# Four-layer graph neural network forward pass on 4096 nodes

A Trainium2 kernel in raw Bass, and a series of changes to it. Each change is traced through the code, then its result is given.

The kernel runs four graph layers over 4096 nodes with 128 features, taking 16 strips of 256 nodes per pass; `ring` unrolls two strips at each end and loops over pairs between. The sync queue moves strips between DRAM and `STG`, `F1R`, `XIN`, `ST32` and `ST16`, while the vector engine writes FP8 edge masks or adjacency copies into `GH`. The tensor engine accumulates 32 neighbour blocks per half strip into PSUM banks, the scalar engine copies these into `EV`, and the vector engine joins the high and low parts in `T4` and forms the next features. Named semaphores counted per strip order the engines against each other, and `Steps` counters order instructions within one engine.

## The inputs

The reference program's inputs, by name, type and shape:

~~~text
x: float32 [4096, 128]
adj: float32 [4096, 4096]
L0_gnn_h0: float32 [4096, 128]
L0_gnn_a: float32 [256, 1]
L0_gnn_temp: float32 [5]
L1_gnn_W_proj: float32 [128, 128]
L1_gnn_b_proj: float32 [128]
L1_gnn_W_gcn: float32 [128, 128]
L1_gnn_b_gcn: float32 [128]
L2_gnn_x2: float32 [4096, 128]
L2_gnn_eps1: float32 [1]
L2_gnn_eps2: float32 [1]
L2_gnn_W1: float32 [3, 128, 128]
L2_gnn_b1: float32 [3, 128]
L2_gnn_W2: float32 [3, 128, 128]
L2_gnn_b2: float32 [3, 128]
L2_gnn_Wm: float32 [128, 256]
L2_gnn_bm: float32 [128]
L3_gnn_input2: float32 [4096, 128]
L3_gnn_a1: float32 [128, 1]
L3_gnn_a2: float32 [128, 1]
~~~

## The kernel

This version passes the check below. Parts that the changes do not touch are left out, as marked.

~~~python
import numpy as np
import concourse.bass as bass
from concourse import mybir
from concourse.alu_op_type import AluOpType as ALU
ACT = mybir.ActivationFunctionType
AX = mybir.AxisListType
F32, F16, BF16 = mybir.dt.float32, mybir.dt.float16, mybir.dt.bfloat16
I32, U8, FP8 = mybir.dt.int32, mybir.dt.uint8, mybir.dt.float8e4
N = 4096
D = 128
T = N // D
SW = 256
S = N // SW
SB = T * SW
RH = 264
RW = 2 * RH
CH = 4
CB = SB // CH
FP8_ONE = 0x38
EXP_BITS = 0x7F800000
LO = 4096.0
VS = 2.0 ** 15
HS = 2.0 ** 11
FS = 2.0 ** 10
TH = 1e-6
LEAK = 0.2
EPS = 1e-5
TOPK = 350
DENOM_MIN = 2.0 ** -22
SEMAPHORES = """
# ... lines 31 to 43 left out
    def __init__(self, eng, sem):
        self.eng, self.sem, self.start, self.n, self.per = eng, sem, 0, 0, None
    def begin(self, strip):
        self.start = 0 if isinstance(strip, int) and strip == 0 else strip * self.per
        self.n = 0
    def end(self):
        if self.per is None:
            self.per = self.n
        assert self.per == self.n
    def did(self, ins):
        ins.then_inc(self.sem, 1)
        self.n += 1
    def sync(self):
        self.eng.wait_ge(self.sem, self.start + self.n)
    def do(self, ins):
        self.did(ins)
        self.sync()
def build(nc, x, adj, h0, a0, temp, w_proj, b_proj, w_gcn, b_gcn, x2, eps1, eps2,
# ... lines 62 to 64 left out
    with ctx:
        def sb(name, shape, dt=F32):
            return ctx.enter_context(nc.sbuf_tensor(name, shape, dt))
        def sem(name):
            return ctx.enter_context(nc.semaphore(name))
        def dram(name, shape, dt=F32):
            return nc.dram_tensor(name, shape, dt)
        AT = sb("AT", [128, S * SB], U8)
        GH = sb("GH", [128, 2, 2, SB], U8)
        R = sb("R", [128, T * RW], F16)
        STG = sb("STG", [128, 4, 512])
        F1R = sb("F1R", [128, 2, SW])
        XIN = sb("XIN", [128, 3, 2, D])
        EV = sb("EV", [128, 2 * RW])
        T4 = sb("T4", [128, 4, D])
        WA = sb("WA", [128, 2, D])
        WB = sb("WB", [128, 2, D])
        ST16 = sb("ST16", [128, 2, RW], F16)
        ST32 = sb("ST32", [128, 2, D])
        WP = sb("WP", [128, D])
        WG = sb("WG", [128, D])
        IDF = sb("IDF", [128, D])
        IDB = sb("IDB", [128, D], BF16)
        TBL = sb("TBL", [128, S, 2, 8])
        CUR = sb("CUR", [128, 2, 8])
        RT = sb("RT", [128, S, 2, 4])
        RTC = sb("RTC", [128, 2, 4])
        DEN = sb("DEN", [128, 2, T])
        DEG = sb("DEG", [128, T])
        F1 = sb("F1", [128, T])
        F2N = sb("F2N", [128, 2, T])
        COL = sb("COL", [128, 48])
        SM = sb("SM", [128, 64])
        MV = sb("MV", [128, 2, 8])
        CO = sb("CO", [128, 6])
        def col(i):
            return COL[:, i:i + 1]
# ... lines 102 to 105 left out
        NW = 12
        GHf = GH[:].bitcast(FP8)
        GH16 = GH[:].bitcast(mybir.dt.uint16)
        GHI = GH[:].bitcast(I32)
# ... lines 110 to 113 left out
        LT = slots[:, 1, 512:512 + 24 * T].rearrange("p (k t) -> p k t", t=T)
# ... lines 115 to 120 left out
        HT = STG[:, 0, 0:SW]
        H2T = STG[:, 1, 0:SW]
        NETS = GH[:, 0, 1, :].bitcast(F32).rearrange("p (l n) -> p l n", n=512)
        ROWS = GH[:, 1, 1, 0:4 * 3 * D].bitcast(F32).rearrange("p (k d) -> p k d", d=D)
        BG, BM, A1R = ROWS[:, 0, :], ROWS[:, 1, :], ROWS[:, 2, :]
        FT = T4[0:T, 0, :]
        F1T = T4[:, 0, 0:T]
        XT = EV[:, 0:6 * T].rearrange("p (k t) -> p k t", t=T)
# ... lines 129 to 133 left out
        ps = [ctx.enter_context(nc.psum_tensor(f"ps{b}", [128, 512], F32)) for b in range(8)]
# ... lines 135 to 144 left out
        BCAST = lambda ap1, n=D: ap1.unsqueeze(2).broadcast_to([128, ap1.shape[1], n])
        def ring(eng, body):
            for s in (0, 1):
                body(s, s, 0)
            with eng.Fori(1, S // 2 - 1) as k:
                body(k * 2, 0, k)
                body(k * 2 + 1, 1, k)
            for s in (S - 2, S - 1):
                body(s, s % 2, S // 2 - 1)
# ... lines 154 to 156 left out
        def _(sp):
            ld = lambda dst, src, s: sp.dma_start(dst, src).then_inc(sm(s), 16)
            ld(PX, tile_rows(x), "x_in")
            a0c = a0.rearrange("(k d) o -> k (d o)", k=2)
# ... lines 161 to 208 left out
            def load_f1(k, s, par, g):
                if g is not None:
                    sp.wait_ge(sm("masks_ready"), g)
                ld(F1R[:, par, :], f1row(k)[bass.ds(s * SW, SW)].partition_broadcast(128), f"f1_in{par}")
            load_f1(0, 0, 0, None)
            load_f1(0, 1, 1, None)
            def l0a(s, par, k):
                def early():
                    load_f1(0, (s + 2) if not (isinstance(s, int) and s >= S - 2) else s + 2 - S, par, 4 * (s + 1))
                def late():
                    if not first(s):
                        store_a(s - 1)
                        sp.wait_ge(sm("feat_ready"), s)
                    ld(XIN[:, 0, :, :], h_d[:, bass.ds(s * 2, 2), :], "xin_a")
                if last(s):
                    early(), late()
                else:
                    load_strip_rows(s + 1, {7: early, 11: late})
            def store_a(s):
                sp.wait_ge(sm("feat_ready"), s + 1)
                ld(feat_d[:, bass.ds(s * 2, 2), :], ST32[:], "feat_stored")
                sp.wait_ge(sm("rb_ready"), s + 1)
                ld(rb_d[:, bass.ds(s * 2, 2), :], ST16[:], "rb_stored")
            ring(sp, l0a)
            store_a(S - 1)
            def load_R(src, width, stored, count, used, usedn, name):
                sp.wait_ge(sm(stored), count)
                sp.wait_ge(sm(used), usedn)
                dst = R[:, 0:T * width].rearrange("p (t c) -> p t c", c=width)
                for c in range(4):
                    ld(dst[:, 8 * c:8 * c + 8, :], src[:, 8 * c:8 * c + 8, :], name + str(c))
# ... lines 240 to 243 left out
            def l0b(s, par, k):
                if not first(s):
                    sp.wait_ge(sm("xin_free_b"), s)
                ld(XIN[:, 0, :, :], xt[:, bass.ds(s * 2, 2), :], "xin_b")
                ld(XIN[:, 1, :, :], feat_d[:, bass.ds(s * 2, 2), :], "xin_b")
                ld(XIN[:, 2, :, :], h0t[:, bass.ds(s * 2, 2), :], "xin_b")
                if not (isinstance(s, int) and s >= S - 2):
                    load_f1(0, s + 2, par, 4 * S + 4 * (s + 1))
                if not first(s):
                    store_b(s - 1)
            def store_b(s):
                sp.wait_ge(sm("x1_ready"), s + 1)
                ld(x1_d[:, bass.ds(s * 2, 2), :], ST32[:], "x1_stored")
                sp.wait_ge(sm("r1_ready"), s + 1)
                ld(r1_d[:, bass.ds(s * 2, 2), 0:256], ST16[:, :, 0:256], "r1_stored")
# ... lines 259 to 270 left out
            def l1(s, par, k):
                if not first(s):
                    sp.wait_ge(sm("xb_ready"), s)
                ld(XIN[:, 0, :, :], x1_d[:, bass.ds(s * 2, 2), :], "xin_1")
                if not first(s):
                    store_1(s - 1)
            def store_1(s):
                sp.wait_ge(sm("xb_ready"), s + 1)
                ld(xb_d[:, bass.ds(s * 2, 2), :], ST32[:], "xb_stored")
                sp.wait_ge(sm("ay_ready"), s + 1)
                ld(ay_d[:, bass.ds(s * 2, 2), :], WB[:], "ay_stored")
                sp.wait_ge(sm("r2_ready"), s + 1)
                ld(r2_d[:, bass.ds(s * 2, 2), 0:256], ST16[:, :, 0:256], "r2_stored")
            ring(sp, l1)
# ... lines 285 to 289 left out
            def l2(s, par, k):
                if not first(s):
                    sp.wait_ge(sm("xin_free_2"), s)
                ld(XIN[:, 0, :, :], xb_d[:, bass.ds(s * 2, 2), :], "xin_2")
                if not first(s):
                    store_2(s - 1)
            def store_2(s):
                sp.wait_ge(sm("xc_ready"), s + 1)
                ld(xc_d[:, bass.ds(s * 2, 2), :], ST32[:], "xc_stored")
# ... lines 299 to 308 left out
            def l3(s, par, k):
                if not first(s):
                    sp.wait_ge(sm("xin_free_3"), s)
                ld(XIN[:, 0, :, :], xc_d[:, bass.ds(s * 2, 2), :], "xin_3")
                ld(XIN[:, 1, :, :], ay_d[:, bass.ds(s * 2, 2), :], "xin_3")
                if not (isinstance(s, int) and s >= S - 2):
                    load_f1(1, s + 2, par, 8 * S + 4 * (s + 1))
                if not first(s):
                    store_3(s - 1)
            ot = tile_rows(out)
            def store_3(s):
                sp.wait_ge(sm("out_ready"), s + 1)
                ld(ot[:, bass.ds(s * 2, 2), :], ST32[:], "out_stored")
            ring(sp, l3)
            store_3(S - 1)
            sp.wait_ge(sm("out_stored"), 16 * S)
        @block.gpsimd
        def _(pool):
            g = Steps(pool, sm("g_pro"))
            g.did(pool.memset(IDF[:], 0.0))
            g.did(pool.memset(IDB[:], 0.0))
            g.sync()
            for m in (IDF, IDB):
                g.did(pool.affine_select(out=m[:], in_=m[:], compare_op=ALU.not_equal, fill=1.0, base=0,
                                         pattern=[[-1, D]], channel_multiplier=1))
            for k in range(3):
                for q in range(2):
                    g.did(pool.memset(CO[:, 3 * q + k:3 * q + k + 1], 1.0 / VS / LO ** k))
            g.did(pool.memset(LT[:, 0, :], -0.5))
            g.did(pool.memset(COL[:, ONE:ONE + 1], 1.0))
            g.did(pool.memset(ST16[:], 0.0))
            g.did(pool.memset(COL[:, MH:MH + 1], -0.5))
            for w in (0, RH):
                g.did(pool.memset(R3[:, :, w + 262:w + 263], 1.0))
                g.did(pool.memset(R3[:, :, w + 263:w + 264], 0.0))
            g.did(pool.memset(X16[:, :, :, 6:7], 1.0))
            g.did(pool.memset(X16[:, :, :, 7:8], 0.0))
            g.sync()
            pool.nop().then_inc(sm("consts_made"), 1)
            pool.wait_ge(sm("var_made"), 1)
            pool.tensor_tensor(LT[:, 2, :], LT[:, 1, :], LT[:, 0, :], ALU.pow).then_inc(sm("rstd_made"), 1)
            pool.wait_ge(sm("maxima_made"), 1)
            pool.partition_all_reduce(COL[:, 0:5], SM[:, 0:5], 128, bass.bass_isa.ReduceOp.max).then_inc(sm("maxima_all"), 1)
            def rstd(phase):
                def body(s, par, k):
                    pool.wait_ge(sm("var_" + phase), s + 1)
                    pool.tensor_tensor(MV[:, :, 3], MV[:, :, 2], col(MH).broadcast_to([128, 2]),
                                       ALU.pow).then_inc(sm("rstd_" + phase), 1)
                with pool.Fori(0, S) as s:
                    body(s, 0, 0)
            rstd("b")
# ... lines 360 to 362 left out
        def _(dve):
            v = Steps(dve, sm("v_pro"))
            ts, tt, stt, red = dve.tensor_scalar, dve.tensor_tensor, dve.scalar_tensor_tensor, dve.tensor_reduce
            lt = lambda k: LT[:, k, :]
            dve.wait_ge(sm("consts_made"), 1)
            dve.wait_ge(sm("x_in"), 16)
            v.do(red(lt(3), PX, AX.X, ALU.add))
            v.do(ts(lt(3), lt(3), 1.0 / D, None, ALU.mult))
            v.do(tt(PT, PX, BCAST(lt(3)), ALU.subtract))
            v.do(tt(PU, PT, PT, ALU.mult))
            v.do(red(lt(1), PU, AX.X, ALU.add))
            ts(lt(1), lt(1), 1.0 / D, EPS, ALU.mult, ALU.add).then_inc(sm("var_made"), 1)
            dve.wait_ge(sm("rstd_made"), 1)
            stt(PH, PT, 0.0, BCAST(lt(2)), ALU.max, ALU.mult).then_inc(sm("h_made"), 1)
            dve.wait_ge(sm("h_made"), 1)
            vec = lambda k: A3[:, k, :].unsqueeze(1).broadcast_to([128, T, D])
            dve.wait_ge(sm("vec_in"), 48)
            v.do(tt(PU, PH, vec(0), ALU.mult))
# ... lines 381 to 390 left out
            v.did(red(SM[:, 1:2], lt(5), AX.X, ALU.max))
            v.did(red(SM[:, 2:3], PY, AX.XY, ALU.max, apply_absolute_value=True))
            v.did(red(SM[:, 3:4], PX2, AX.XY, ALU.max, apply_absolute_value=True))
            v.do(red(SM[:, 4:5], WG[:], AX.X, ALU.max, apply_absolute_value=True))
            v.do(ts(SM[:, 4:5], SM[:, 4:5], float(D), None, ALU.mult))
            dve.engine_nop().then_inc(sm("maxima_made"), 1)
            dve.wait_ge(sm("f1_ps"), 1)
            dve.tensor_copy(FT, ps[7][0:T, 0:D]).then_inc(sm("f1t_made"), 1)
            dve.wait_ge(sm("maxima_all"), 1)
            v.do(ts(SM[:, 8:11], COL[:, AMY:AMG + 1], 1e-30, None, ALU.max))
# ... lines 401 to 419 left out
            def factors(u, up):
                v.did(dve.tensor_copy(TBLt[:, :, 0], u))
                v.did(tt(TBLt[:, :, 1], u, u, ALU.mult))
                v.did(dve.tensor_copy(TBLt[:, :, 2], up))
                v.did(tt(TBLt[:, :, 3], up, up, ALU.mult))
# ... lines 425 to 428 left out
            def extras(va, vb, dst):
                VV, RR = LT[:, 20:24, :], slots[:, 1, 3584:3584 + 4 * T].rearrange("p (k t) -> p k t", t=T)
# ... lines 431 to 470 left out
            for j, (src, scale, hi, lo) in enumerate(jobs):
                if j < 4:
                    tt(PT, src, BCAST(scale), ALU.mult).then_inc(sm("scaled_made"), 1)
                else:
                    ts(PT, src, scale, None, ALU.mult).then_inc(sm("scaled_made"), 1)
# ... lines 476 to 478 left out
                v.sync()
                stt(lo, hi, -LO, PU, ALU.mult, ALU.add).then_inc(sm("job_done"), 1)
                dve.wait_ge(sm("job_done"), j + 1)
            m = Steps(dve, sm("v_mask"))
            def masks(layer, s, par, k, chunks):
                q = s + layer * S
                mk = F2N[:, 0 if layer < 2 else 1, :]
                for ch in chunks:
                    if ch == 0:
                        dve.wait_ge(sm(f"f1_in{par}"), (k + layer * (S // 2) + 1) * 16)
                        if layer == 0 and not (isinstance(s, int) and s < 2):
                            dve.wait_ge(sm("prod_a"), 2 * (s - 1))
                        if layer == 1 and isinstance(s, int) and s < 2:
                            dve.wait_ge(sm("prod_a"), 2 * (S + s - 1))
                        elif layer == 1:
                            dve.wait_ge(sm("prod_b"), 2 * (s - 1))
                        if layer == 2 and not (isinstance(s, int) and s < 2):
                            dve.wait_ge(sm("prod_3"), 2 * (s - 1))
                    if layer == 0:
                        dve.wait_ge(sm("at_ready"), s * 8 + (2 * ch + 2))
                    for jb in range(8 * ch, 8 * ch + 8):
                        last_ = ts(GH[:, par, 0, jb * SW:(jb + 1) * SW], F1R[:, par, :], mk[:, jb:jb + 1],
                                   float(FP8_ONE), ALU.is_gt, ALU.mult)
                    last_.then_inc(sm("v_mask"), 1)
# ... lines 503 to 508 left out
            def softmax_sums(w, s, layer):
                w.do(dve.tensor_copy(CUR[:], TBL[:, bass.ds(s, 1), :, :].rearrange("p o i w -> p (o i) w")))
                w.do(tt(SM[:, 0:24].rearrange("p (q k) -> p q k", k=6), EVq[:, :, 256:262],
                        CO[:].unsqueeze(1).broadcast_to([128, 4, 6]), ALU.mult))
                w.do(red(SM[:, 24:32], SM[:, 0:24].rearrange("p (q k) -> p q k", k=3), AX.X, ALU.add))
                w.do(tt(SM[:, 32:40].rearrange("p (i w) -> p i w", i=2), SM[:, 24:32].rearrange("p (i w) -> p i w", i=2),
                        CUR[:, :, 0:4], ALU.mult))
                four = SM[:, 32:40].rearrange("p (i g w) -> p i g w", i=2, g=2)
                dq = SM[:, 40:44].rearrange("p (i w) -> p i w", i=2)
                w.do(tt(dq, four[:, :, 0, :], four[:, :, 1, :], ALU.add))
                w.did(dve.tensor_copy(DEN[:, layer, bass.ds(s * 2, 2)], dq[:, :, 0]))
                w.do(dve.reciprocal(SM[:, 44:46], dq[:, :, 0]))
                return dq, SM[:, 44:46]
            def combine(w, s, ev, name):
                stt(T4[:], ev[:, :, 128:256], 1.0 / LO, ev[:, :, 0:128], ALU.mult, ALU.add).then_inc(sm(name), 1)
                w.sync()
                dve.wait_ge(sm(name), s + 1)
            wa = Steps(dve, sm("v_a"))
            def filter_1(s):
                wa.begin(s)
                dve.wait_ge(sm("ev_a"), s * 2 + 2)
                dq, rd = softmax_sums(wa, s, 0)
                wa.do(tt(SM[:, 46:48], dq[:, :, 1], rd, ALU.mult))
                wa.do(stt(RTC[:, :, 2], SM[:, 46:48], 0.5, rd, ALU.mult, ALU.mult))
                wa.did(stt(RTC[:, :, 0:2], CUR[:, :, 0:4:2], 1.0 / HS, BCAST(rd, 2), ALU.mult, ALU.mult))
                wa.do(ts(RTC[:, :, 3], RTC[:, :, 2], -1.0, col(OMC2), ALU.mult, ALU.add))
                wa.did(dve.tensor_copy(RT[:, bass.ds(s, 1), :, :].rearrange("p o i w -> p (o i) w"), RTC[:]))
                combine(wa, s, EVq, "ev_free_a")
                dve.wait_ge(sm("xin_a"), s * 16 + 16)
                for it in range(2):
                    wa.did(ts(WA[:, it, :], T4[:, 2 * it + 1, :], RTC[:, it, 1:2], None, ALU.mult))
                wa.sync()
                for it in range(2):
                    wa.did(stt(WA[:, it, :], T4[:, 2 * it, :], RTC[:, it, 0:1], WA[:, it, :], ALU.mult, ALU.add))
                wa.sync()
                for it in range(2):
                    wa.did(stt(WA[:, it, :], XIN[:, 0, it, :], RTC[:, it, 3:4], WA[:, it, :], ALU.mult, ALU.add))
                wa.sync()
                wa.do(ts(WB[:], WA[:], TH, -TH, ALU.min, ALU.max))
                if not first(s):
                    dve.wait_ge(sm("feat_stored"), s * 16)
                tt(ST32[:], WA[:], WB[:], ALU.subtract).then_inc(sm("feat_ready"), 1)
            def filter_2(s):
                dve.wait_ge(sm("hi_a"), s + 1)
                stt(ST16q[:, :, 128:256], ST16q[:, :, 0:128], -LO, T4[:], ALU.mult, ALU.add).then_inc(sm("rb_ready"), 1)
                wa.end()
            masks(0, 0, 0, 0, range(CH))
            def l0a(s, par, k):
                if first(s):
                    masks(0, 1, 1, 0, range(CH))
                    return
                filter_1(s - 1)
                nxt = (1, 0, 0, 0) if last(s) else (0, s + 1, 1 - par, k if par == 0 else k + 1)
                masks(*nxt, range(0, 1))
                filter_2(s - 1)
                masks(*nxt, range(1, CH))
            ring(dve, l0a)
            filter_1(S - 1)
            filter_2(S - 1)
            t0 = RTt[:, :, 2]
            v.did(ts(t0, t0, c(1), col(C1C0), ALU.mult, ALU.add))
            dve.wait_ge(sm("rb_ready"), S)
            v.sync()
            v.do(ts(F1T, t0, col(NC3), c(1), ALU.mult, ALU.add))
            for i in range(2):
                v.did(stt(RTt[:, :, i], RTt[:, :, i], HS / FS, F1T, ALU.mult, ALU.mult))
            v.sync()
            wb = Steps(dve, sm("v_b"))
            dve.wait_ge(sm("feat_stored"), 16 * S)
            def normalise(w, src, phase):
                for it in range(2):
                    w.did(dve.bn_stats(SM[:, 48 + 6 * it:54 + 6 * it], src[:, it, :]))
                w.sync()
                dve.memset(MV[:, :, 5:6], 0.0)
                for it in range(2):
                    w.did(dve.bn_aggr(MV[:, it, 0:2], SM[:, 48 + 6 * it:54 + 6 * it]))
                w.sync()
                ts(MV[:, :, 2], MV[:, :, 1], EPS, None, ALU.add).then_inc(sm("var_" + phase), 1)
            def normalise_2(s, phase):
                dve.wait_ge(sm("rstd_" + phase), s + 1)
                stt(MV[:, :, 4], MV[:, :, 0], -1.0, MV[:, :, 3], ALU.mult, ALU.mult).then_inc(sm("norm_" + phase), 1)
            def feed_1(s):
                wb.begin(s)
                wb.do(dve.tensor_copy(RTC[:], RT[:, bass.ds(s, 1), :, :].rearrange("p o i w -> p (o i) w")))
                dve.wait_ge(sm("ev_b"), s * 2 + 2)
                if not first(s):
                    dve.wait_ge(sm("r1_ready"), s)
                combine(wb, s, EVq, "ev_free_b")
                dve.wait_ge(sm("xin_b"), s * 48 + 48)
                wb.do(stt(WA[:], XIN[:, 2, :, :], col(K2), XIN[:, 0, :, :], ALU.mult, ALU.add))
                for it in range(2):
                    ins = stt(WA[:, it, :], XIN[:, 1, it, :], RTC[:, it, 2:3], WA[:, it, :], ALU.mult, ALU.add)
                ins.then_inc(sm("xin_free_b"), 1)
                dve.wait_ge(sm("xin_free_b"), s + 1)
                for it in range(2):
                    wb.did(stt(WA[:, it, :], T4[:, 2 * it, :], RTC[:, it, 0:1], WA[:, it, :], ALU.mult, ALU.add))
                wb.sync()
                if not first(s):
                    dve.wait_ge(sm("x1_stored"), s * 16)
                for it in range(2):
                    ins = stt(ST32[:, it, :], T4[:, 2 * it + 1, :], RTC[:, it, 1:2], WA[:, it, :], ALU.mult, ALU.add)
                ins.then_inc(sm("x1_ready"), 1)
                dve.wait_ge(sm("x1_ready"), s + 1)
                normalise(wb, ST32, "b")
            def feed_2(s):
                dve.wait_ge(sm("hi_b"), s + 1)
                stt(ST16[:, :, 128:256], ST16[:, :, 0:128], -LO, T4[:, 0:2, :], ALU.mult, ALU.add)\
                    .then_inc(sm("r1_ready"), 1)
                wb.end()
            def l0b(s, par, k):
                nxt = None if last(s) else (1, s + 1, 1 - par, k if par == 0 else k + 1)
                if first(s):
                    masks(*nxt, range(CH))
                    return
                feed_1(s - 1)
                if nxt:
                    masks(*nxt, range(0, 1))
                normalise_2(s - 1, "b")
                if nxt:
                    masks(*nxt, range(1, CH))
                feed_2(s - 1)
# ... lines 630 to 633 left out
            def copy_strip(phase, s, par):
                if not (isinstance(s, int) and s < 2):
                    dve.wait_ge(sm("prod_" + phase), 2 * (s - 1))
                at = AT[:, bass.ds(s * SB, SB)].bitcast(mybir.dt.uint16)
                dve.tensor_copy(GH16[:, par, 0, :], at).then_inc(sm("copy_" + phase), 1)
            dve.wait_ge(sm("prod_b"), 2 * S)
            copy_strip("1", 0, 0)
            for b in range(2):
                dve.wait_ge(sm("w8_ps"), b + 1)
                dve.tensor_copy(W8T[:, 4 * b:4 * b + 4, :], ps[6 + b][:].rearrange("p (b d) -> p b d", d=D))\
                    .then_inc(sm("w8t_ready"), 1)
            w1s = Steps(dve, sm("v_1"))
            dve.wait_ge(sm("x1_stored"), 16 * S)
            dve.wait_ge(sm("rows3_in"), 48)
            two = lambda r: r.unsqueeze(1).broadcast_to([128, 2, D])
            def prune(s):
                w1s.begin(s)
                dve.wait_ge(sm("ev_1"), s * 2 + 2)
                if not first(s):
                    dve.wait_ge(sm("r2_ready"), s)
                combine(w1s, s, EV5, "ev_free_1")
                w1s.do(stt(WA[:], T4[:, 0:4:2, :], col(CG), two(BG), ALU.mult, ALU.add))
                dve.wait_ge(sm("xin_1"), s * 16 + 16)
                if not first(s):
                    dve.wait_ge(sm("xb_stored"), s * 16)
                stt(ST32[:], WA[:], 0.0, XIN[:, 0, :, :], ALU.max, ALU.add).then_inc(sm("xb_ready"), 1)
                dve.wait_ge(sm("xb_ready"), s + 1)
                if not first(s):
                    dve.wait_ge(sm("ay_stored"), s * 16)
                ts(WB[:], T4[:, 1:4:2, :], col(CSY), None, ALU.mult).then_inc(sm("ay_ready"), 1)
                normalise(w1s, ST32, "1")
                normalise_2(s, "1")
                dve.wait_ge(sm("hi_1"), s + 1)
                stt(ST16[:, :, 128:256], ST16[:, :, 0:128], -LO, T4[:, 2:4, :], ALU.mult, ALU.add)\
                    .then_inc(sm("r2_ready"), 1)
                w1s.end()
            def l1(s, par, k):
                if not last(s):
                    copy_strip("1", s + 1, 1 - par)
                if not first(s):
                    prune(s - 1)
# ... lines 675 to 680 left out
            def merge(s):
# ... lines 682 to 684 left out
                dve.wait_ge(sm("net_ps0"), s + 1)
                dve.tensor_copy(NETS[:, 0, :], ps[4][:]).then_inc(sm("net_sb0"), 1)
                dve.wait_ge(sm("xin_2"), s * 16 + 16)
                tt(WA[:], XIN[:, 0, :, :], two(BM), ALU.add).then_inc(sm("xin_free_2"), 1)
# ... lines 689 to 691 left out
                dve.wait_ge(sm("net_ps4"), s + 1)
                tt(ST32[:], WA[:], ps[7][:, 0:SW].rearrange("p (i d) -> p i d", d=D), ALU.add).then_inc(sm("xc_ready"), 1)
                dve.wait_ge(sm("xc_ready"), s + 1)
                normalise(w2s, ST32, "2")
# ... lines 696 to 700 left out
            def l2(s, par, k):
                if not last(s):
                    copy_strip("2", s + 1, 1 - par)
                if not first(s):
                    merge(s - 1)
# ... lines 706 to 714 left out
            dve.wait_ge(sm("f1_ps"), 2)
            dve.tensor_copy(FT, ps[7][0:T, 0:D]).then_inc(sm("f1t_made"), 1)
            dve.engine_nop().then_inc(sm("u3_wanted"), 1)
            dve.wait_ge(sm("u3_made"), 1)
# ... lines 719 to 745 left out
            def l3(s, par, k):
                nxt = None if last(s) else (2, s + 1, 1 - par, k if par == 0 else k + 1)
                if not first(s):
                    attend(s - 1)
                if nxt:
                    masks(*nxt, range(CH))
# ... lines 752 to 754 left out
        def _(act):
            A = act.activation
            ap = Steps(act, sm("a_pro"))
            act.wait_ge(sm("w_in"), 16 * NW)
            act.wait_ge(sm("consts_made"), 1)
            ap.did(A(COL[:, E5:E5 + 5], COL[:, C0:C0 + 5], ACT.Exp, scale=-1.0))
            ap.do(A(col(TG), col(ONE), ACT.Tanh))
# ... lines 762 to 769 left out
            def keep_transposed(s, r):
                if isinstance(s, int) and s == 2 and r == 0:
                    for name, n in (("h_stored", 16), ("r3_stored", 64), ("r2x_stored", 16), ("r1y_stored", 16)):
                        act.wait_ge(sm(name), n)
                act.wait_ge(sm("rows_used"), s * 16 + (2 * r + 2))
                cp, it = r // 2, r % 2
                dst = AT[:, bass.ds(s * SB, SB)].rearrange("p (j i) -> p j i", i=SW)[:, 8 * cp:8 * cp + 8, it * D:(it + 1) * D]
                A(dst, ps[r % 2][:].bitcast(BF16).rearrange("p (j i) -> p j i", i=D), ACT.Copy, scale=float(FP8_ONE))\
                    .then_inc(sm("at_ready"), 1)
            def evacuate(phase, s, it, banks, width):
                act.wait_ge(sm("prod_" + phase), s * 2 + (it + 1))
                if it == 0 and not first(s):
                    act.wait_ge(sm("ev_free_" + phase), s)
                elif it == 0 and phase != "a":
                    act.wait_ge(sm("ev_free_" + {"b": "a", "1": "b", "2": "1", "3": "2"}[phase]), S)
                for n, b in enumerate(banks):
                    ins = A(EV[:, (it * len(banks) + n) * width:(it * len(banks) + n + 1) * width], ps[b][:, 0:width], ACT.Copy)
                ins.then_inc(sm("ev_" + phase), 1)
            for r in range(8):
                keep_transposed(0, r)
            def split_feat(s):
                act.wait_ge(sm("feat_ready"), s + 1)
                if not first(s):
                    act.wait_ge(sm("rb_stored"), s * 16)
                for it in range(2):
                    for g in range(2):
                        A(ST16[:, it, g * RH:g * RH + D], ST32[:, it, :], ACT.Copy, scale=CUR[:, it, 4 + g:5 + g])
                        ins = A(T4[:, 2 * it + g, :], ST32[:, it, :], ACT.Copy, scale=CUR[:, it, 6 + g:7 + g])
                ins.then_inc(sm("hi_a"), 1)
# ... lines 799 to 814 left out
            def project(s):
# ... lines 816 to 820 left out
                act.wait_ge(sm("ht_ps"), s + 1)
                A(HT, ps[0][:, 0:SW], ACT.Copy).then_inc(sm("ht_sb"), 1)
                act.wait_ge(sm("pj_ps"), s + 1)
                A(H2T, ps[1][:, 0:SW], ACT.Tanh, bias=col(BP)).then_inc(sm("h2_sb"), 1)
                act.wait_ge(sm("g_ps"), s + 1)
                ab.do(A(WB[:], ps[6][:, 0:SW].rearrange("p (i d) -> p i d", d=D), ACT.Copy, scale=col(SG)))
# ... lines 827 to 832 left out
            def l0b(s, par, k):
                if not first(s):
                    evacuate("b", s - 1, 1, (4, 5), RH)
                    project(s - 1)
                evacuate("b", s, 0, (2, 3), RH)
# ... lines 838 to 842 left out
            def split_1(s):
                a1s.begin(s)
                act.wait_ge(sm("norm_1"), s + 1)
                for it in range(2):
                    a1s.did(A(T4[:, it, :], ST32[:, it, :], ACT.Relu, bias=MV[:, it, 4:5], scale=MV[:, it, 3:4]))
                a1s.sync()
                if not first(s):
                    act.wait_ge(sm("r2_stored"), s * 16)
                A(ST16[:, :, 0:D], T4[:, 0:2, :], ACT.Copy, scale=HS)
                A(T4[:, 2:4, :], T4[:, 0:2, :], ACT.Copy, scale=HS * LO).then_inc(sm("hi_1"), 1)
                a1s.end()
            def l1(s, par, k):
                if not first(s):
                    evacuate("1", s - 1, 1, (2 * (1 - par) + 1,), 512)
                    split_1(s - 1)
                evacuate("1", s, 0, (2 * par,), 512)
# ... lines 859 to 862 left out
            def nets(s):
                for l in range(3):
                    act.wait_ge(sm(f"net_ps{l + 1}"), s + 1)
                    for j in range(2):
                        ins = A(NETS[:, l + 1, j * SW:(j + 1) * SW], ps[5 + l % 2][:, j * SW:(j + 1) * SW], ACT.Relu,
                          bias=col(B6 + 3 * j + l), scale=(col(AX1 + j) if l == 0 else 1.0))
                    ins.then_inc(sm(f"net_sb{l + 1}"), 1)
                act.wait_ge(sm("norm_2"), s + 1)
                for it in range(2):
                    ins = A(WB[:, it, :], ST32[:, it, :], ACT.Relu, bias=MV[:, it, 4:5], scale=MV[:, it, 3:4])
                ins.then_inc(sm("hb_2"), 1)
            def l2(s, par, k):
                if not first(s):
                    evacuate("2", s - 1, 1, (2 * (1 - par) + 1,), 512)
                    nets(s - 1)
                evacuate("2", s, 0, (2 * par,), 512)
# ... lines 879 to 883 left out
            def l3(s, par, k):
                if not first(s):
                    evacuate("3", s - 1, 1, (4, 5), RH)
                evacuate("3", s, 0, (2, 3), RH)
            ring(act, l3)
            evacuate("3", S - 1, 1, (4, 5), RH)
        @block.tensor
        def _(pe):
            def transpose_pair(s, r):
                cp, it = r // 2, r % 2
                if not (isinstance(s, int) and s == 0 and r < 2):
                    pe.wait_ge(sm("at_ready"), s * 8 + (r - 1))
                for cc in range(2):
                    q = cp * 4 + it * 2 + cc
                    pe.wait_ge(sm(f"rows_in{q % 4}"), s * 64 + 16 * (q // 4 + 1))
                    rows = STG[:, q % 4, :].bitcast(BF16).rearrange("p (c two) -> p c two", two=2)
                    for b in range(4):
                        o = (cc * 4 + b) * D
                        ins = pe.transpose(ps[r % 2][:].bitcast(BF16)[:, o:o + D], rows[:, b * D:(b + 1) * D, 1], IDB[:])
                    ins.then_inc(sm("rows_used"), 1)
            def gate(s, bank, fresh):
                if not isinstance(s, int):
                    pe.matmul(ps[bank][:, 511:512], IDB[:], IDB[:, 0:1], start=fresh, stop=True, skip_group_check=True)
            def two_halves(phase, q0, s, par, r_ready, hooks):
                for u in range(16):
                    if u in hooks:
                        hooks[u]()
                    it, c8 = u // 8, u % 8
                    if c8 == 0 and not first(s):
                        pe.wait_ge(sm("ev_" + phase), s * 2 + (it - 1))
                    if it == 0 and c8 % 2 == 0:
                        pe.wait_ge(sm("masks_ready"), (s + q0) * 4 + (c8 // 2 + 1))
                        if first(s):
                            r_ready(c8 // 2)
                    if c8 == 0 or (it == 0 and c8 % 2 == 0):
                        gate(s, 2 + 2 * it, c8 == 0)
                    for jb in range(4 * c8, 4 * c8 + 4):
                        for g in range(2):
                            b = 2 + 2 * it + g
                            o = jb * SW + it * D
                            ins = pe.matmul(ps[b][:, 0:RH], GHf[:, par, g, o:o + D], R3[:, jb, g * RH:(g + 1) * RH],
                                            start=jb == 0, stop=jb == T - 1, skip_group_check=True)
                    if c8 == 7:
                        ins.then_inc(sm("prod_" + phase), 1)
            pe.wait_ge(sm("consts_made"), 1)
            for r in range(2):
                transpose_pair(0, r)
            pe.wait_ge(sm("f1_done"), 1)
            pe.transpose(ps[7][0:T, 0:D], F1[:], IDF[:]).then_inc(sm("f1_ps"), 1)
            for r in range(2, 8):
                transpose_pair(0, r)
            def l0a(s, par, k):
                hooks = {} if last(s) else {2 * r: (lambda r=r: transpose_pair(s + 1, r)) for r in range(8)}
                two_halves("a", 0, s, par, lambda c: pe.wait_ge(sm("job_done"), 2), hooks)
            ring(pe, l0a)
            def norm_transposed(s):
                pe.wait_ge(sm("hb_b"), s + 1)
                for it in range(2):
                    ins = pe.transpose(ps[0][:, it * D:(it + 1) * D], WB[:, it, :], IDF[:])
                ins.then_inc(sm("ht_ps"), 1)
            def proj(s):
                pe.wait_ge(sm("ht_sb"), s + 1)
                pe.matmul(ps[1][:, 0:SW], WP[:], HT, start=True, stop=True).then_inc(sm("pj_ps"), 1)
            def gcn(s):
                pe.wait_ge(sm("h2_sb"), s + 1)
                for it in range(2):
                    ins = pe.matmul(ps[6][:, it * D:(it + 1) * D], H2T[:, it * D:(it + 1) * D], WG[:], start=True, stop=True)
                ins.then_inc(sm("g_ps"), 1)
            def l0b(s, par, k):
                hooks = {} if first(s) else {8: lambda: norm_transposed(s - 1), 10: lambda: proj(s - 1), 13: lambda: gcn(s - 1)}
                two_halves("b", S, s, par, lambda c: pe.wait_ge(sm(f"R_b{c}"), 16), hooks)
            ring(pe, l0b)
            norm_transposed(S - 1)
            proj(S - 1)
            gcn(S - 1)
            def one_half(phase, s, par, hooks):
                pe.wait_ge(sm("copy_" + phase), s + 1)
                for u in range(16):
                    if u in hooks:
                        hooks[u]()
                    it, c8 = u // 8, u % 8
                    if c8 == 0 and not (isinstance(s, int) and s < 2):
                        pe.wait_ge(sm("ev_" + phase), s * 2 + (it - 3))
                    if first(s) and it == 0 and c8 % 2 == 0:
                        pe.wait_ge(sm(f"R_{phase}{c8 // 2}"), 16)
                    if c8 == 0:
                        gate(s, 2 * par + it, True)
                    for jb in range(4 * c8, 4 * c8 + 4):
                        o = jb * SW + it * D
                        ins = pe.matmul(ps[2 * par + it][:], GHf[:, par, 0, o:o + D], R5[:, jb, :],
                                        start=jb == 0, stop=jb == T - 1)
                    if c8 == 7:
                        ins.then_inc(sm("prod_" + phase), 1)
            pe.wait_ge(sm("w8_in"), 16 * 8)
            pe.wait_ge(sm("hi_b"), S)
            for b in range(2):
                for j in range(4):
                    ins = pe.transpose(ps[6 + b][:, j * D:(j + 1) * D], W8[:, 4 * b + j, :], IDF[:])
                ins.then_inc(sm("w8_ps"), 1)
            ring(pe, lambda s, par, k: one_half("1", s, par, {}))
            pe.wait_ge(sm("w8t_ready"), 2)
            def net_in(s):
                pe.wait_ge(sm("ev_free_2"), s + 1)
                for j in range(2):
                    for it in range(2):
                        o = (2 * j + it) * D
                        ins = pe.transpose(ps[4][:, o:o + D], T4[:, 2 * it + j, :], IDF[:])
                ins.then_inc(sm("net_ps0"), 1)
            def net_layer(s, l):
                pe.wait_ge(sm(f"net_sb{l}"), s + 1)
                for j in range(2):
                    ins = pe.matmul(ps[5 + l % 2][:, j * SW:(j + 1) * SW], W8T[:, 3 * j + l, :],
                                    NETS[:, l, j * SW:(j + 1) * SW], start=True, stop=True)
                ins.then_inc(sm(f"net_ps{l + 1}"), 1)
            def net_out(s):
                pe.wait_ge(sm("net_sb3"), s + 1)
                if not first(s):
                    pe.wait_ge(sm("xc_ready"), s)
                for it in range(2):
                    for j in range(2):
                        o = j * SW + it * D
                        ins = pe.matmul(ps[7][:, it * D:(it + 1) * D], NETS[:, 3, o:o + D], W8T[:, 6 + j, :],
                                        start=j == 0, stop=j == 1)
                ins.then_inc(sm("net_ps4"), 1)
            def l2(s, par, k):
                hooks = {} if first(s) else {3: lambda: net_in(s - 1), 5: lambda: net_layer(s - 1, 0),
                                             8: lambda: net_layer(s - 1, 1), 10: lambda: net_layer(s - 1, 2),
                                             13: lambda: net_out(s - 1)}
                one_half("2", s, par, hooks)
            ring(pe, l2)
            net_in(S - 1)
            for l in range(3):
                net_layer(S - 1, l)
            net_out(S - 1)
            pe.wait_ge(sm("f1_done"), 2)
            pe.transpose(ps[7][0:T, 0:D], F1[:], IDF[:]).then_inc(sm("f1_ps"), 1)
            ring(pe, lambda s, par, k: two_halves("3", 2 * S, s, par, lambda c: pe.wait_ge(sm(f"R_3{c}"), 16), {}))
_INS = ["x", "adj", "L0_gnn_h0", "L0_gnn_a", "L0_gnn_temp", "L1_gnn_W_proj", "L1_gnn_b_proj", "L1_gnn_W_gcn",
        "L1_gnn_b_gcn", "L2_gnn_x2", "L2_gnn_eps1", "L2_gnn_eps2", "L2_gnn_W1", "L2_gnn_b1", "L2_gnn_W2", "L2_gnn_b2",
        "L2_gnn_Wm", "L2_gnn_bm", "L3_gnn_input2", "L3_gnn_a1", "L3_gnn_a2"]
def kernel(**inputs):
    import numpy as _np
# ... lines 1026 to 1030 left out
    for name in _INS:
        a = _np.ascontiguousarray(inputs[name])
        arrays[f"in_{name}_dram"] = a
        args.append(nc.dram_tensor(f"in_{name}_dram", a.shape, _mybir.dt.from_np(a.dtype), kind="ExternalInput").ap())
    out = nc.dram_tensor("out_0_dram", (N, D), _mybir.dt.float32, kind="ExternalOutput").ap()
# ... lines 1036 to 1039 left out
~~~

## The check

Each version is built for the chip and then run in the instruction-level simulator with its race detector on. The run must end, and the outputs must be finite and agree with the reference within bounds. A version can fail by a data race (a PSUM bank conflict among them), a semaphore race, a deadlock, NaN or inf, wrong values, a read of memory that it has not written, or a refusal by the build. The simulator fills memory that was never written with NaN and refuses most reads of bytes that still belong to an earlier tile.

## Change 1, to the kernel above

~~~diff
--- before.py
+++ after.py
@@ -922,7 +922,7 @@
                             b = 2 + 2 * it + g
                             o = jb * SW + it * D
                             ins = pe.matmul(ps[b][:, 0:RH], GHf[:, par, g, o:o + D], R3[:, jb, g * RH:(g + 1) * RH],
-                                            start=jb == 0, stop=jb == T - 1, skip_group_check=True)
+                                            start=jb == 0, stop=jb == T - 1)
                     if c8 == 7:
                         ins.then_inc(sm("prod_" + phase), 1)
             pe.wait_ge(sm("consts_made"), 1)
@@ -966,8 +966,6 @@
                         pe.wait_ge(sm("ev_" + phase), s * 2 + (it - 3))
                     if first(s) and it == 0 and c8 % 2 == 0:
                         pe.wait_ge(sm(f"R_{phase}{c8 // 2}"), 16)
-                    if c8 == 0:
-                        gate(s, 2 * par + it, True)
                     for jb in range(4 * c8, 4 * c8 + 4):
                         o = jb * SW + it * D
                         ins = pe.matmul(ps[2 * par + it][:], GHf[:, par, 0, o:o + D], R5[:, jb, :],
~~~

The change drops `skip_group_check=True` from the accumulating matmuls of `two_halves` and removes the `gate` call from `one_half`. Two things are to be checked: whether each `two_halves` accumulation group stays valid and intact while `gate` still writes column 511 of the same bank, and whether the first matmul of each half in `one_half` remains ordered after the `copy_` and `ev_` waits without `gate`.

In `two_halves` each bank `b = 2 + 2 * it + g` gets 32 matmuls on columns 0:264, with `start` at `jb == 0` and `stop` at `jb == T - 1`; the hooks write banks 0, 1 and 6. `gate` keeps its own `skip_group_check=True` and writes only column 511 of bank 2 or 4. At `c8 == 0` it starts afresh after the `ev_` wait and before the group's own start. The Trainium skill's PSUM page says a starting matmul clears the bank's bits, not its data, and no group is open in that bank at this point, so nothing open is lost. At `c8` 2, 4 and 6 `fresh` is false and clears nothing, and `evacuate` reads columns 0:264 only. Every group is whole.

In `one_half`, the `copy_` wait for `s + 1` heads the strip, and at `c8 == 0` the `ev_` wait asks for 2s + it - 3. The bank's previous user, strip s - 2, reaches exactly 2(s - 2) + it + 1. The `gate` call issued no wait or increment of its own, so both waits still stand before the `jb == 0` matmul, whose start overwrites all 512 columns.

Verdict: it passes the check.

Result: the version passed the check.

## Change 2, on top of change 1

~~~diff
--- before.py
+++ after.py
@@ -336,7 +336,6 @@
                     g.did(pool.memset(CO[:, 3 * q + k:3 * q + k + 1], 1.0 / VS / LO ** k))
             g.did(pool.memset(LT[:, 0, :], -0.5))
             g.did(pool.memset(COL[:, ONE:ONE + 1], 1.0))
-            g.did(pool.memset(ST16[:], 0.0))
             g.did(pool.memset(COL[:, MH:MH + 1], -0.5))
             for w in (0, RH):
                 g.did(pool.memset(R3[:, :, w + 262:w + 263], 1.0))
@@ -530,7 +529,7 @@
                 dq, rd = softmax_sums(wa, s, 0)
                 wa.do(tt(SM[:, 46:48], dq[:, :, 1], rd, ALU.mult))
                 wa.do(stt(RTC[:, :, 2], SM[:, 46:48], 0.5, rd, ALU.mult, ALU.mult))
-                wa.did(stt(RTC[:, :, 0:2], CUR[:, :, 0:4:2], 1.0 / HS, BCAST(rd, 2), ALU.mult, ALU.mult))
+                wa.did(stt(RTC[:, :, 0:2], CUR[:, :, 0:4:2], 0.5 / HS, BCAST(rd, 2), ALU.mult, ALU.mult))
                 wa.do(ts(RTC[:, :, 3], RTC[:, :, 2], -1.0, col(OMC2), ALU.mult, ALU.add))
                 wa.did(dve.tensor_copy(RT[:, bass.ds(s, 1), :, :].rearrange("p o i w -> p (o i) w"), RTC[:]))
                 combine(wa, s, EVq, "ev_free_a")
@@ -571,7 +570,7 @@
             v.sync()
             v.do(ts(F1T, t0, col(NC3), c(1), ALU.mult, ALU.add))
             for i in range(2):
-                v.did(stt(RTt[:, :, i], RTt[:, :, i], HS / FS, F1T, ALU.mult, ALU.mult))
+                v.did(stt(RTt[:, :, i], RTt[:, :, i], 2.0 * HS / FS, F1T, ALU.mult, ALU.mult))
             v.sync()
             wb = Steps(dve, sm("v_b"))
             dve.wait_ge(sm("feat_stored"), 16 * S)
@@ -579,7 +578,7 @@
                 for it in range(2):
                     w.did(dve.bn_stats(SM[:, 48 + 6 * it:54 + 6 * it], src[:, it, :]))
                 w.sync()
-                dve.memset(MV[:, :, 5:6], 0.0)
+                dve.wait_ge(sm("consts_made"), 1)
                 for it in range(2):
                     w.did(dve.bn_aggr(MV[:, it, 0:2], SM[:, 48 + 6 * it:54 + 6 * it]))
                 w.sync()
@@ -649,8 +648,6 @@
             def prune(s):
                 w1s.begin(s)
                 dve.wait_ge(sm("ev_1"), s * 2 + 2)
-                if not first(s):
-                    dve.wait_ge(sm("r2_ready"), s)
                 combine(w1s, s, EV5, "ev_free_1")
                 w1s.do(stt(WA[:], T4[:, 0:4:2, :], col(CG), two(BG), ALU.mult, ALU.add))
                 dve.wait_ge(sm("xin_1"), s * 16 + 16)
@@ -901,9 +898,8 @@
                         o = (cc * 4 + b) * D
                         ins = pe.transpose(ps[r % 2][:].bitcast(BF16)[:, o:o + D], rows[:, b * D:(b + 1) * D, 1], IDB[:])
                     ins.then_inc(sm("rows_used"), 1)
-            def gate(s, bank, fresh):
-                if not isinstance(s, int):
-                    pe.matmul(ps[bank][:, 511:512], IDB[:], IDB[:, 0:1], start=fresh, stop=True, skip_group_check=True)
+            def plain_wait():
+                pe.wait_ge(sm("consts_made"), 1)
             def two_halves(phase, q0, s, par, r_ready, hooks):
                 for u in range(16):
                     if u in hooks:
@@ -915,8 +911,7 @@
                         pe.wait_ge(sm("masks_ready"), (s + q0) * 4 + (c8 // 2 + 1))
                         if first(s):
                             r_ready(c8 // 2)
-                    if c8 == 0 or (it == 0 and c8 % 2 == 0):
-                        gate(s, 2 + 2 * it, c8 == 0)
+                    plain_wait()
                     for jb in range(4 * c8, 4 * c8 + 4):
                         for g in range(2):
                             b = 2 + 2 * it + g
@@ -966,6 +961,7 @@
                         pe.wait_ge(sm("ev_" + phase), s * 2 + (it - 3))
                     if first(s) and it == 0 and c8 % 2 == 0:
                         pe.wait_ge(sm(f"R_{phase}{c8 // 2}"), 16)
+                    plain_wait()
                     for jb in range(4 * c8, 4 * c8 + 4):
                         o = jb * SW + it * D
                         ins = pe.matmul(ps[2 * par + it][:], GHf[:, par, 0, o:o + D], R5[:, jb, :],
~~~

The change removes the `ST16` memset, the `MV` column memset, the `r2_ready` wait in `prune` and the `gate` matmuls, and moves a factor of two between `RTC` and `RTt`. Two things are to be checked: whether every column of `ST16` that `store_a` sends to `rb_d` is written beforehand, and whether every reader of `RTC[:, :, 0:2]`, including `filter_1` itself, gets correctly scaled coefficients.

`ST16` holds 2 × 528 = 1056 elements per partition. For strip 0, `split_feat` writes four runs of 128 and `filter_2` writes four more through `ST16q[:, :, 128:256]`, at most 1024 elements. `store_a(0)` waits for `rb_ready`, then sends all of `ST16[:]` to `rb_d`. The remaining 32, eight after each 256-column group, were covered by `g.did(pool.memset(ST16[:], 0.0))`, which is gone. That DMA therefore reads memory never written. The `combine` that takes the products of these rows, in `feed_1`, uses only columns 0:256 of each product group, so on a chip this fault alone would not reach its sums.

`RTC[:, :, 0:2]` now carries `0.5 / HS`. `feed_1` gets it back through `RTt` with `2.0 * HS / FS`, so its coefficients are right, but `filter_1` has already built `WA` from the halved ones. That second fault shows only when outputs are compared. The missing `r2_ready` wait leaves `combine` in `prune` unordered after the earlier read of `T4`, but that is in layer 1. The store of strip 0 in layer 0 comes first.

Verdict: it reads memory that it has not written, or goes out of bounds.

Result: the version read memory that it had not written, or went out of bounds.

~~~text
RuntimeError: Attempt to read data for sbuf tensor ST16 (id: 16) accessed memory that's partially uninitialized
~~~

## Change 3, to the kernel above

~~~diff
--- before.py
+++ after.py
@@ -530,7 +530,7 @@
                 dq, rd = softmax_sums(wa, s, 0)
                 wa.do(tt(SM[:, 46:48], dq[:, :, 1], rd, ALU.mult))
                 wa.do(stt(RTC[:, :, 2], SM[:, 46:48], 0.5, rd, ALU.mult, ALU.mult))
-                wa.did(stt(RTC[:, :, 0:2], CUR[:, :, 0:4:2], 1.0 / HS, BCAST(rd, 2), ALU.mult, ALU.mult))
+                wa.did(stt(RTC[:, :, 0:2], CUR[:, :, 0:4:2], 0.5 / HS, BCAST(rd, 2), ALU.mult, ALU.mult))
                 wa.do(ts(RTC[:, :, 3], RTC[:, :, 2], -1.0, col(OMC2), ALU.mult, ALU.add))
                 wa.did(dve.tensor_copy(RT[:, bass.ds(s, 1), :, :].rearrange("p o i w -> p (o i) w"), RTC[:]))
                 combine(wa, s, EVq, "ev_free_a")
@@ -571,7 +571,7 @@
             v.sync()
             v.do(ts(F1T, t0, col(NC3), c(1), ALU.mult, ALU.add))
             for i in range(2):
-                v.did(stt(RTt[:, :, i], RTt[:, :, i], HS / FS, F1T, ALU.mult, ALU.mult))
+                v.did(stt(RTt[:, :, i], RTt[:, :, i], 2.0 * HS / FS, F1T, ALU.mult, ALU.mult))
             v.sync()
             wb = Steps(dve, sm("v_b"))
             dve.wait_ge(sm("feat_stored"), 16 * S)
~~~

The change halves the constant that forms `RTC[:, :, 0:2]` in `filter_1` and doubles the constant that later rescales `RTt`. Two things are to be checked: whether the sums that `filter_1` itself builds in `WA` from `RTC[:, it, 0:2]` keep their correct scale, and whether the coefficients that `feed_1` reads back through `RT` equal those of the original.

`filter_1` forms `RTC[:, :, 0:2]` from `CUR`, `rd` and now `0.5 / HS`. In the same call it sums `T4[:, 2 * it + 1, :]` times `RTC[:, it, 1:2]`, `T4[:, 2 * it, :]` times `RTC[:, it, 0:1]`, and `XIN[:, 0, it, :]` times `RTC[:, it, 3:4]`. Column 3 comes from column 2, which keeps its old constants. The two neighbour terms are halved while the own-node term is not, so `WA` is not even a uniform multiple of the right sum. The doubled constant acts on `RTt` after `filter_1(S - 1)`, when all 16 strips of `ST32` have been formed.

`RT` keeps a copy of `RTC`, and the rescale gives 0.5 / HS × 2 HS / FS = 1 / FS, equal to the former 1 / HS × HS / FS. `feed_1` thus reads correct coefficients. Its inputs are not correct: `XIN[:, 1, it, :]` is loaded from `feat_d`, which `store_a` filled from the wrong `ST32`. The error enters `x1` and travels through the later layers into the output.

Verdict: it gives wrong values.

Result: the version gave wrong values.

~~~text
output 0 (4096, 128): relative error 3.963e-02 (under 2e-2 is asked for); farthest at (2041, 77): -10.497498512268066 for -8.715280532836914
~~~

## Change 4, to the kernel above

~~~diff
--- before.py
+++ after.py
@@ -1006,8 +1006,8 @@
                                         start=j == 0, stop=j == 1)
                 ins.then_inc(sm("net_ps4"), 1)
             def l2(s, par, k):
-                hooks = {} if first(s) else {3: lambda: net_in(s - 1), 5: lambda: net_layer(s - 1, 0),
-                                             8: lambda: net_layer(s - 1, 1), 10: lambda: net_layer(s - 1, 2),
+                hooks = {} if first(s) else {4: lambda: net_in(s - 1), 7: lambda: net_layer(s - 1, 0),
+                                             9: lambda: net_layer(s - 1, 1), 11: lambda: net_layer(s - 1, 2),
                                              13: lambda: net_out(s - 1)}
                 one_half("2", s, par, hooks)
             ring(pe, l2)
~~~

The change moves the `net_in` hook and the three `net_layer` hooks of the tensor engine's `l2` to later steps of `one_half`, leaving `net_out` at 13. Two things are to be checked: whether the waits in the moved hooks form no cycle with `nets`, `merge` and `evacuate`, and whether `ps[4]` to `ps[6]` and `NETS` are each consumed before they are rewritten.

The hooks of strip s serve strip s - 1 at steps 4, 7, 9, 11 and 13. A hook runs before its step's matmuls, so `net_in` and layer 0 still precede the `prod_2` increment of step 7, and the rest fall before that of step 15. The one new order against a wait is that layer 1 follows step 8's wait for `ev_2` at 2s - 2. That count comes from `evacuate` of strip s - 2, half 1, fed by products of strip s - 2 and placed before `nets(s - 2)` on the scalar queue. It needs nothing from the current hooks, so no circle closes.

`net_layer(s - 1, 0)` waits for `net_sb0`, raised by the copy out of `ps[4]`. Layer 1 waits for `net_sb1`, raised after `ps[5]` is read, before layer 2 rewrites `ps[5]`; layer 2 waits for `net_sb2`, after `ps[6]` is read; `net_out` waits for `net_sb3`, after layer 2's `ps[5]` is read, before the next strip's layer 0. Each `NETS` level is rewritten only after the next strip's `net_ps` count, which follows this strip's matmuls in the tensor engine's completion order. Products use banks 0 to 3.

Verdict: it passes the check.

Result: the version passed the check.

## Change 5, to the kernel above

~~~diff
--- before.py
+++ after.py
@@ -530,7 +530,7 @@
                 dq, rd = softmax_sums(wa, s, 0)
                 wa.do(tt(SM[:, 46:48], dq[:, :, 1], rd, ALU.mult))
                 wa.do(stt(RTC[:, :, 2], SM[:, 46:48], 0.5, rd, ALU.mult, ALU.mult))
-                wa.did(stt(RTC[:, :, 0:2], CUR[:, :, 0:4:2], 1.0 / HS, BCAST(rd, 2), ALU.mult, ALU.mult))
+                wa.did(stt(RTC[:, :, 0:2], CUR[:, :, 0:4:2], 0.5 / HS, BCAST(rd, 2), ALU.mult, ALU.mult))
                 wa.do(ts(RTC[:, :, 3], RTC[:, :, 2], -1.0, col(OMC2), ALU.mult, ALU.add))
                 wa.did(dve.tensor_copy(RT[:, bass.ds(s, 1), :, :].rearrange("p o i w -> p (o i) w"), RTC[:]))
                 combine(wa, s, EVq, "ev_free_a")
@@ -571,7 +571,7 @@
             v.sync()
             v.do(ts(F1T, t0, col(NC3), c(1), ALU.mult, ALU.add))
             for i in range(2):
-                v.did(stt(RTt[:, :, i], RTt[:, :, i], HS / FS, F1T, ALU.mult, ALU.mult))
+                v.did(stt(RTt[:, :, i], RTt[:, :, i], 2.0 * HS / FS, F1T, ALU.mult, ALU.mult))
             v.sync()
             wb = Steps(dve, sm("v_b"))
             dve.wait_ge(sm("feat_stored"), 16 * S)
@@ -649,8 +649,6 @@
             def prune(s):
                 w1s.begin(s)
                 dve.wait_ge(sm("ev_1"), s * 2 + 2)
-                if not first(s):
-                    dve.wait_ge(sm("r2_ready"), s)
                 combine(w1s, s, EV5, "ev_free_1")
                 w1s.do(stt(WA[:], T4[:, 0:4:2, :], col(CG), two(BG), ALU.mult, ALU.add))
                 dve.wait_ge(sm("xin_1"), s * 16 + 16)
~~~

The change moves a factor of two from the constant for `RTC[:, :, 0:2]` to the one that rescales `RTt`, and removes the `r2_ready` wait from `prune`. Two things are to be checked: whether `filter_1` still builds `WA` with correctly scaled `RTC` coefficients, and whether `combine` overwrites `T4` only after the previous strip's `ST16` update has read it.

`filter_1` forms `RTC[:, :, 0:2]` with `0.5 / HS` and uses it at once for the two `T4` terms of `WA`; the `2.0 * HS / FS` on `RTt` comes only after the last strip. `feed_1` gets its former coefficients, but the features in `ST32` hold halved neighbour terms. That is a value fault, seen only when outputs are compared at the end.

`prune` of one strip ends with the `stt` that reads `T4[:, 2:4, :]` into `ST16` and raises `r2_ready`. The next `prune` waits for `ev_1` at 2s + 2, then `combine` overwrites all of `T4[:]`. That `ev_1` count follows `split_1(s - 1)` on the scalar queue, which waited for `norm_1` from `normalise_2`, the vector instruction just before the `stt`. The chain therefore stops one instruction short of the read. `copy_strip` waits for `prod_1`, tensor work that does not depend on the `stt` either. The Trainium skill's VectorE page calls the gap between two vector instructions no data-visibility fence. The overwrite is unordered after the read, and the race is met in layer 1, before any comparison.

Verdict: it fails with a data race.

Result: the version failed with a data race.

~~~text
RaceCondition: Single-core race (core 0)
WRITE(T4) without proper synchronization with prior op READ(T4) which is DVE instruction #2035, but this WRITE is only synchronized with DVE instructions through #2034.
Prior Instruction I-2656 : DVE TensorScalarPtr wait:S[hi_1]>=1 out=[dt.float16@ST16_set+128:[[1056, 128], [528, 2], [1, 128]]] in=[dt.float16@ST16_set:[[1056, 128], [528, 2], [1, 128]], -4096, dt.float32@T4_set+256:[[512, 128], [1, 256]]] op0=AluOpType.mult reverse0=False op1=AluOpType.add reverse1=False apply_transpose=False is_tensor_scalar_addr=False is_scalar_tensor_tensor=True is_tensor_tensor_scan=False negate_second_output=False  update:S[r2_ready]++1
[cut]
~~~

## Change 6, on top of change 1

~~~diff
--- before.py
+++ after.py
@@ -530,7 +530,7 @@
                 dq, rd = softmax_sums(wa, s, 0)
                 wa.do(tt(SM[:, 46:48], dq[:, :, 1], rd, ALU.mult))
                 wa.do(stt(RTC[:, :, 2], SM[:, 46:48], 0.5, rd, ALU.mult, ALU.mult))
-                wa.did(stt(RTC[:, :, 0:2], CUR[:, :, 0:4:2], 1.0 / HS, BCAST(rd, 2), ALU.mult, ALU.mult))
+                wa.did(stt(RTC[:, :, 0:2], CUR[:, :, 0:4:2], 0.5 / HS, BCAST(rd, 2), ALU.mult, ALU.mult))
                 wa.do(ts(RTC[:, :, 3], RTC[:, :, 2], -1.0, col(OMC2), ALU.mult, ALU.add))
                 wa.did(dve.tensor_copy(RT[:, bass.ds(s, 1), :, :].rearrange("p o i w -> p (o i) w"), RTC[:]))
                 combine(wa, s, EVq, "ev_free_a")
@@ -571,7 +571,7 @@
             v.sync()
             v.do(ts(F1T, t0, col(NC3), c(1), ALU.mult, ALU.add))
             for i in range(2):
-                v.did(stt(RTt[:, :, i], RTt[:, :, i], HS / FS, F1T, ALU.mult, ALU.mult))
+                v.did(stt(RTt[:, :, i], RTt[:, :, i], 2.0 * HS / FS, F1T, ALU.mult, ALU.mult))
             v.sync()
             wb = Steps(dve, sm("v_b"))
             dve.wait_ge(sm("feat_stored"), 16 * S)
@@ -579,7 +579,7 @@
                 for it in range(2):
                     w.did(dve.bn_stats(SM[:, 48 + 6 * it:54 + 6 * it], src[:, it, :]))
                 w.sync()
-                dve.memset(MV[:, :, 5:6], 0.0)
+                dve.wait_ge(sm("consts_made"), 1)
                 for it in range(2):
                     w.did(dve.bn_aggr(MV[:, it, 0:2], SM[:, 48 + 6 * it:54 + 6 * it]))
                 w.sync()
@@ -649,8 +649,6 @@
             def prune(s):
                 w1s.begin(s)
                 dve.wait_ge(sm("ev_1"), s * 2 + 2)
-                if not first(s):
-                    dve.wait_ge(sm("r2_ready"), s)
                 combine(w1s, s, EV5, "ev_free_1")
                 w1s.do(stt(WA[:], T4[:, 0:4:2, :], col(CG), two(BG), ALU.mult, ALU.add))
                 dve.wait_ge(sm("xin_1"), s * 16 + 16)
@@ -901,9 +899,8 @@
                         o = (cc * 4 + b) * D
                         ins = pe.transpose(ps[r % 2][:].bitcast(BF16)[:, o:o + D], rows[:, b * D:(b + 1) * D, 1], IDB[:])
                     ins.then_inc(sm("rows_used"), 1)
-            def gate(s, bank, fresh):
-                if not isinstance(s, int):
-                    pe.matmul(ps[bank][:, 511:512], IDB[:], IDB[:, 0:1], start=fresh, stop=True, skip_group_check=True)
+            def plain_wait():
+                pe.wait_ge(sm("consts_made"), 1)
             def two_halves(phase, q0, s, par, r_ready, hooks):
                 for u in range(16):
                     if u in hooks:
@@ -915,8 +912,7 @@
                         pe.wait_ge(sm("masks_ready"), (s + q0) * 4 + (c8 // 2 + 1))
                         if first(s):
                             r_ready(c8 // 2)
-                    if c8 == 0 or (it == 0 and c8 % 2 == 0):
-                        gate(s, 2 + 2 * it, c8 == 0)
+                    plain_wait()
                     for jb in range(4 * c8, 4 * c8 + 4):
                         for g in range(2):
                             b = 2 + 2 * it + g
@@ -966,6 +962,7 @@
                         pe.wait_ge(sm("ev_" + phase), s * 2 + (it - 3))
                     if first(s) and it == 0 and c8 % 2 == 0:
                         pe.wait_ge(sm(f"R_{phase}{c8 // 2}"), 16)
+                    plain_wait()
                     for jb in range(4 * c8, 4 * c8 + 4):
                         o = jb * SW + it * D
                         ins = pe.matmul(ps[2 * par + it][:], GHf[:, par, 0, o:o + D], R5[:, jb, :],
~~~

The change moves a factor of two between `RTC` and `RTt`, replaces the `MV` memset and the `gate` matmuls with waits on `consts_made`, and drops the `r2_ready` wait from `prune`. Two things are to be checked: whether `filter_1` still builds `WA` with correctly scaled `RTC` coefficients, and whether `combine` in `prune` overwrites `T4` only after the previous strip's reads of it.

`filter_1` multiplies `WA`'s two `T4` terms by `RTC[:, it, 0:1]` and `RTC[:, it, 1:2]`, now built with `0.5 / HS`. The compensating `2.0 * HS / FS` touches `RTt` after all strips are filtered. It restores the coefficients for `feed_1` but not the features already written to `ST32`. This fault waits for the comparison of outputs.

In `prune(s - 1)` the last steps are `normalise_2`, which raises `norm_1`, and then the `stt` that waits for `hi_1`, reads `T4[:, 2:4, :]` and raises `r2_ready`. In `prune(s)`, `combine` writes the whole of `T4[:]` after waiting for `ev_1` at 2s + 2. The scalar engine raises that count after `split_1(s - 1)`, whose wait on `norm_1` covers vector work through `normalise_2` only. The `prod_1` wait in `copy_strip` covers products, and the new `consts_made` waits are met from the prologue on, so neither reaches the `stt`. Queue order on the vector engine is not completion. The write to `T4` races with the previous strip's read during layer 1, ahead of any output check.

Verdict: it fails with a data race.

Result: the version failed with a data race.

~~~text
RaceCondition: Single-core race (core 0)
WRITE(T4) without proper synchronization with prior op READ(T4) which is DVE instruction #2018, but this WRITE is only synchronized with DVE instructions through #2017.
Prior Instruction I-2656 : DVE TensorScalarPtr wait:S[hi_1]>=1 out=[dt.float16@ST16_set+128:[[1056, 128], [528, 2], [1, 128]]] in=[dt.float16@ST16_set:[[1056, 128], [528, 2], [1, 128]], -4096, dt.float32@T4_set+256:[[512, 128], [1, 256]]] op0=AluOpType.mult reverse0=False op1=AluOpType.add reverse1=False apply_transpose=False is_tensor_scalar_addr=False is_scalar_tensor_tensor=True is_tensor_tensor_scan=False negate_second_output=False  update:S[r2_ready]++1
[cut]
~~~
